# A change to a kernel

A Trainium2 kernel in Tile for eight cores. Each change is traced through the code before it is run; then its result is given, and at the end why.

## The inputs

From the reference program:

~~~python
kernel_name = 'mk_xattn_seq_d2_seqx_r4_cb2633'
~~~

The reference program's inputs, by name, type and shape, before any split over the cores:

~~~text
x: bfloat16 [32, 112, 512]
ctx_2048: bfloat16 [32, 375, 512]
mask_Bx1xSxS2_ff0: bfloat16 [32, 1, 112, 375]
L0_xattn_Wq: bfloat16 [512, 512]
L0_xattn_bq: bfloat16 [512]
L0_xattn_Wk: bfloat16 [512, 128]
L0_xattn_bk: bfloat16 [128]
L0_xattn_Wv: bfloat16 [512, 128]
L0_xattn_bv: bfloat16 [128]
L0_xattn_Wo: bfloat16 [512, 512]
L0_xattn_bo: bfloat16 [512]
L0_xattn_gamma: bfloat16 [512]
L0_xattn_beta: bfloat16 [512]
L1_xattn_Wq: bfloat16 [512, 512]
L1_xattn_bq: bfloat16 [512]
L1_xattn_Wk: bfloat16 [512, 128]
L1_xattn_bk: bfloat16 [128]
L1_xattn_Wv: bfloat16 [512, 128]
L1_xattn_bv: bfloat16 [128]
L1_xattn_Wo: bfloat16 [512, 512]
L1_xattn_bo: bfloat16 [512]
L1_xattn_gamma: bfloat16 [512]
L1_xattn_beta: bfloat16 [512]
~~~

## The kernel

This version passes the check below.

~~~python
from concourse import masks, mybir
B16 = mybir.dt.bfloat16
F32 = mybir.dt.float32
ALU = mybir.AluOpType
ACTF = mybir.ActivationFunctionType
ET = mybir.EngineType
NB, L, S, H = 4, 112, 375, 512
NC, SC = 3, 125
CSHIFT = 65.0
EPS = 1e-6
HL = L // 2
def input_shard_spec():
    return {
        "x": (("core_a", "core_b", "hbm"), None, None),
        "ctx_2048": (("core_a", "core_b", "hbm"), None, None),
        "mask_Bx1xSxS2_ff0": (("core_a", "core_b", "hbm"), None, None, None),
    }
def kernel(tc, ins, outs):
    nc = tc.nc
    out = outs[0]
    x_d, ctx_d, mask_d = ins["x"], ins["ctx_2048"], ins["mask_Bx1xSxS2_ff0"]
    W = [{k: ins[f"L{l}_xattn_{k}"] for k in ("Wq", "bq", "Wk", "bk", "Wv", "bv", "Wo", "bo", "gamma", "beta")}
         for l in range(2)]
    V, P, A, PE = nc.vector, nc.gpsimd, nc.scalar, nc.tensor
    with tc.sbuf_pool(name="res", bufs=1) as res, \
         tc.sbuf_pool(name="wk", bufs=2) as wk, \
         tc.sbuf_pool(name="pp", bufs=12) as ppool, \
         tc.psum_pool(name="ps_s", bufs=3) as ps_s, \
         tc.psum_pool(name="ps_m", bufs=2) as ps_m, \
         tc.manual_schedule(engines={ET.PE, ET.DVE, ET.Activation, ET.Pool}):
        ctx = [res.tile([128, NC, H], B16, name=f"ctx{b}") for b in range(NB)]
        xin = [res.tile([L, H], B16, name=f"xin{b}") for b in range(NB)]
        wq = [res.tile([128, 4, H], B16, name=f"wq{l}") for l in range(2)]
        wqp = [res.tile([128, 4, 4, 128], B16, name=f"wqp{l}") for l in range(2)]
        wkk = [res.tile([128, 4, 128], B16, name=f"wk{l}") for l in range(2)]
        wv = res.tile([128, 4, 2, 128], B16, name="wv")
        wo = [res.tile([128, 4, H], B16, name=f"wo{l}") for l in range(2)]
        brow = res.tile([10, 128], B16, name="brow")
        mrow = res.tile([NB, S], B16, name="mrow")
        vecs = {(k, l): res.tile([L, H], B16, name=f"{k}{l}b") for k in ("bo", "gamma", "beta") for l in range(2)}
        junk = res.tile([128, 512], B16, name="junk")
        def wview(a):
            return a[:, :].rearrange("(k p) n -> p k n", p=128)
        dq = nc.sync.dma_start
        cview = [ctx_d[b].rearrange("(c s) d -> s c d", s=SC) for b in range(NB)]
        dq(out=ctx[0][0:SC, 0, :], in_=cview[0][:, 0, :])
        A.dma_start(out=xin[0][:], in_=x_d[0])
        dq(out=wkk[0][:], in_=wview(W[0]["Wk"]))
        A.dma_start(out=wq[0][:], in_=wview(W[0]["Wq"]))
        for l in range(2):
            dq(out=brow[4 * l:4 * l + 4, :].rearrange("j (g d) -> j g d", d=16),
               in_=W[l]["bq"][:].rearrange("(g j d) -> j g d", j=4, d=16))
            dq(out=brow[8 + l:9 + l, :], in_=W[l]["bv"][:].unsqueeze(0))
        dq(out=mrow[:], in_=mask_d[:, 0, 0, :])
        dq(out=ctx[0][0:SC, 1:3, :], in_=cview[0][:, 1:3, :])
        for l in range(2):
            dq(out=wv[:, :, l, :], in_=wview(W[l]["Wv"]))
        dq(out=ctx[1][0:SC], in_=cview[1])
        dq(out=xin[1][:], in_=x_d[1])
        def load_wo(l):
            v = W[l]["Wo"][:, :].rearrange("(g j d) n -> g d j n", j=4, d=16)
            for g in range(8):
                dq(out=wo[l][16 * g:16 * g + 16, :, :], in_=v[g])
        load_wo(0)
        for k in ("bo", "gamma", "beta"):
            dq(out=vecs[k, 0][:], in_=W[0][k][:].partition_broadcast(L))
        for b in (2, 3):
            dq(out=ctx[b][0:SC], in_=cview[b])
            dq(out=xin[b][:], in_=x_d[b])
            if b == 2:
                dq(out=wkk[1][:], in_=wview(W[1]["Wk"]))
        dq(out=wq[1][:], in_=wview(W[1]["Wq"]))
        load_wo(1)
        for k in ("bo", "gamma", "beta"):
            dq(out=vecs[k, 1][:], in_=W[1][k][:].partition_broadcast(L))
        V.memset(junk[:], 0.0)
        A.preload_act_table(ACTF.Exp)
        ident = res.tile([128, 128], B16, name="ident")
        masks.make_identity(nc, ident[:])
        eo = res.tile([128, 2], F32, name="eo")
        ctxT = res.tile([128, 4, NB * NC, 128], B16, name="ctxT")
        K = res.tile([128, 2, NB, 2, NC, 128], B16, name="K")
        P.memset(ctxT[:, :, :, SC:128], 0.0)
        P.memset(K[:, :, :, :, :, SC:128].rearrange("p l b e c s -> p (l b e c) s"), 0.0)
        mhalf = res.tile([L, 1], F32, name="mhalf")
        P.memset(mhalf[:], -0.5)
        Vp = [res.tile([SC, NC, 2, 8, 32], B16, name=f"Vp{b}") for b in range(NB)]
        Q = [[res.tile([128, 4, L], B16, name=f"Q{l}{b}") for b in range(NB)] for l in range(2)]
        resid = [[res.tile([L, H], B16, name=f"r{l}{b}") for b in range(NB)] for l in range(2)]
        x1 = [res.tile([L, H], B16, name=f"x1{b}") for b in range(NB)]
        O = [[res.tile([128, 448], B16, name=f"O{l}{b}") for b in range(NB)] for l in range(2)]
        Rc = res.tile([128, 16, 2, 7], F32, name="Rc")
        bT = res.tile([128, 10], F32, name="bT")
        bvT = [res.tile([128, L], B16, name=f"bvT{l}") for l in range(2)]
        bobc = [res.tile([L, H], F32, name=f"bobc{l}") for l in range(2)]
        emb = res.tile([SC, NC, NB], B16, name="emb")
        emf = res.tile([SC, NC, NB], F32, name="emf")
        pieces = [(0, 0, L), (1, 0, L), (2, 0, L), (3, 0, HL), (3, HL, HL)]
        mine = [res.tile([n, H], B16, name=f"mine{i}") for i, (_, _, n) in enumerate(pieces)]
        every = [res.tile([n, 8, H], B16, name=f"every{i}") for i, (_, _, n) in enumerate(pieces)]
        wt = ps_m.tile([128, 448], F32, name="warm", tag="misc")
        for _ in range(5):
            PE.matmul(out=wt[:], lhsT=junk[:, 0:128], rhs=junk[:, 0:448], start=True, stop=True)
        idv = ident[:, :].rearrange("p (a e d) -> p a e d", e=2, d=16)
        for e in range(2):
            V.tensor_reduce(out=eo[:, e:e + 1], in_=idv[:, :, e, :], op=ALU.add, axis=mybir.AxisListType.XY)
        lowq = []
        def pop():
            if lowq:
                lowq.pop(0)()
        def flush():
            while lowq:
                pop()
        def mt(shape, dt, name):
            return ps_m.tile(shape, dt, name=name, tag="misc")
        def perm(l, j, eng):
            src = wq[l][:].rearrange("p k (g j d) -> p k g j d", j=4, d=16)[:, :, :, j, :]
            dst = wqp[l][:].rearrange("p k j (g d) -> p k j g d", d=16)[:, :, j, :, :]
            if eng is A:
                A.copy(out=dst, in_=src)
            else:
                eng.tensor_copy(out=dst, in_=src)
        def ctx_tr(m, b, c, i):
            for k in range(4):
                PE.transpose(out=m[:, i, k, 0:SC], in_=ctx[b][0:SC, c, 128 * k:128 * k + 128],
                             identity=ident[0:SC, 0:SC])
        def t_T(b, cs):
            m = mt([128, len(cs), 4, 128], B16, "mct")
            for i, c in enumerate(cs):
                ctx_tr(m, b, c, i)
            V.tensor_copy(out=ctxT[:, :, b * NC + cs[0]:b * NC + cs[-1] + 1, 0:SC].rearrange("p k c s -> p c k s"),
                          in_=m[:, :, :, 0:SC])
            pop()
        def kmm(dst, l, b, c0, c1):
            for k in range(4):
                PE.matmul(out=dst, lhsT=wkk[l][:, k, :], rhs=ctxT[:, k, b * NC + c0:b * NC + c1, 0:SC],
                          start=(k == 0), stop=(k == 3))
        def t_K(l, b):
            m = mt([128, NC, SC], F32, "mk")
            kmm(m[:], l, b, 0, NC)
            ks = wk.tile([128, 1], F32, name="ks")
            kj = wk.tile([128, 75], F32, name="kj")
            V.tensor_scalar(out=kj[:], in0=m[:].rearrange("p c (a f) -> p (c a) f", f=5)[:, :, 2],
                            scalar1=1.0 / 75, scalar2=0.0, op0=ALU.mult, op1=ALU.add, accum_out=ks[:])
            pop()
            kc = wk.tile([128, NC, SC], B16, name="kc")
            V.tensor_scalar(out=kc[:], in0=m[:], scalar1=ks[:], scalar2=None, op0=ALU.subtract)
            pop()
            for e, eng in ((0, V), (1, P)):
                eng.tensor_scalar(out=K[:, l, b, e, :, 0:SC], in0=kc[:], scalar1=eo[:, e:e + 1], scalar2=None,
                                  op0=ALU.mult)
        def t_V(b, l):
            m = mt([128, NC, 128], F32, "mv")
            for c in range(NC):
                for k in range(4):
                    PE.matmul(out=m[:, c], lhsT=ctxT[:, k, b * NC + c, :], rhs=wv[:, k, l, :],
                              start=(k == 0), stop=(k == 3))
            for c in range(NC):
                V.tensor_scalar(out=Vp[b][:, c, l, :, 0:16], in0=m[0:SC, c].rearrange("p (g d) -> p g d", d=16),
                                scalar1=emf[:, c, b:b + 1], scalar2=None, op0=ALU.mult)
                pop()
        def em_fill(b):
            for c in range(NC):
                P.tensor_copy(out=Vp[b][:, c, :, :, 16:32].rearrange("p l g d -> p (l g) d"),
                              in_=emb[:, c, b:b + 1].unsqueeze(2).to_broadcast([SC, 16, 16]))
        def x_tr(m, src):
            for k in range(4):
                PE.transpose(out=m[:, k, :], in_=src[:, 128 * k:128 * k + 128], identity=ident[0:L, 0:L])
        xts = {}
        def t_xT(l, b):
            m = mt([128, 4, L], B16, "mxt")
            x_tr(m, xin[b] if l == 0 else x1[b])
            xt = wk.tile([128, 4, L], B16, name="xt")
            V.tensor_copy(out=xt[:], in_=m[:])
            pop()
            xts[l, b] = xt
        def qmm(m, l, xt, j):
            for k in range(4):
                PE.matmul(out=m, lhsT=wqp[l][:, k, j, :], rhs=xt[:, k, :], start=(k == 0), stop=(k == 3))
        def qev(l, b, m, j0, j1):
            V.tensor_tensor(out=Q[l][b][:, j0:j1, :], in0=m,
                            in1=bT[:, 4 * l + j0:4 * l + j1].unsqueeze(2).to_broadcast([128, j1 - j0, L]),
                            op=ALU.add)
        def t_Q(l, b):
            xt = xts.pop((l, b))
            m = mt([128, 4, L], F32, "mq")
            for j in range(4):
                qmm(m[:, j, :], l, xt, j)
            qev(l, b, m[:], 0, 4)
            pop()
        def t_BO(l):
            m = mt([L, H], F32, "mbo")
            for j in range(4):
                PE.matmul(out=m[:], lhsT=bvT[l][:], rhs=wo[l][:, j, :], start=(j == 0), stop=(j == 3))
            V.tensor_tensor(out=bobc[l][:], in0=m[:], in1=vecs["bo", l][:], op=ALU.add)
        def t_resid0(b):
            P.tensor_tensor(out=resid[0][b][:], in0=xin[b][:], in1=bobc[0][:], op=ALU.add)
        def t_OP(l, b, r0, n, dst, last=False):
            flush()
            m = mt([n, H], F32, "mo")
            PE.matmul(out=m[:], lhsT=ident[0:L, r0:r0 + n], rhs=resid[l][b][:], start=True, stop=False)
            for j in range(4):
                if n == L:
                    lhsT = O[l][b][:, L * j:L * j + L]
                else:
                    o = 224 * (r0 // HL) + HL * j
                    lhsT = O[l][b][:, o:o + HL]
                PE.matmul(out=m[:], lhsT=lhsT, rhs=wo[l][:, j, :], start=False, stop=(j == 3))
            st = wk.tile([n, 6], F32, name="st")
            V.bn_stats(out=st[:], in_=m[:])
            mv = wk.tile([n, 2], F32, name="mvv")
            rs = wk.tile([n, 1], F32, name="rs")
            t = wk.tile([n, H], F32, name="t")
            def ln1():
                V.bn_aggr(out=mv[:], in_=st[:])
                P.tensor_scalar(out=rs[:], in0=mv[:, 1:2], scalar1=EPS, scalar2=None, op0=ALU.add)
                P.tensor_tensor(out=rs[:], in0=rs[:], in1=mhalf[0:n], op=ALU.pow)
            def ln2():
                V.scalar_tensor_tensor(out=t[:], in0=m[:], scalar=mv[:, 0:1], in1=vecs["gamma", l][0:n, :],
                                       op0=ALU.subtract, op1=ALU.mult)
                if last:
                    V.scalar_tensor_tensor(out=dst[:], in0=t[:], scalar=rs[:, 0:1], in1=vecs["beta", l][0:n, :],
                                           op0=ALU.mult, op1=ALU.add)
                else:
                    P.tensor_scalar(out=t[:], in0=t[:], scalar1=rs[:, 0:1], scalar2=None, op0=ALU.mult)
                    P.tensor_tensor(out=dst[:], in0=t[:], in1=vecs["beta", l][0:n, :], op=ALU.add)
            lowq.extend([ln1, ln2])
            if last:
                flush()
        def t_resid1(b):
            P.tensor_tensor(out=resid[1][b][:], in0=x1[b][:], in1=bobc[1][:], op=ALU.add)
        units = [(l, b, h, c) for l in range(2) for b in range(NB) for h in range(2) for c in range(NC)]
        NU = len(units)
        pt = {}
        def by_rows(l, b):
            return l == 1 and b == 3
        def scores(u):
            l, b, h, c = units[u]
            sa = [ps_s.tile([128, 2, 512], F32, name="sc", tag="sc") for _ in range(2)]
            for e in range(2):
                for r in range(4):
                    rows = slice(32 * r, 32 * r + 32)
                    if by_rows(l, b):
                        rhs = Q[l][b][rows, :, HL * h:HL * h + HL]
                    else:
                        rhs = Q[l][b][rows, 2 * h:2 * h + 2, :]
                    PE.matmul(out=sa[r // 2][:, r % 2, 224 * e:224 * e + 224], lhsT=K[rows, l, b, e, c, :], rhs=rhs,
                              start=True, stop=True, tile_position=(32 * r, 0), skip_group_check=True)
            return sa
        def exps(u, sa):
            pt[u] = []
            for i in range(2):
                p = ppool.tile([SC, 2, 448], B16, name="pt", tag="pt")
                A.activation(out=p[:], in_=sa[i][0:SC, :, 0:448], func=ACTF.Exp, bias=-CSHIFT, scale=0.25)
                pt[u].append(p)
        d1s = {}
        def av(g):
            l, b, h, _ = units[3 * g]
            t = mt([128, 448], F32, "nd")
            for c in range(NC):
                p = pt.pop(3 * g + c)
                for e in range(2):
                    for q in range(4):
                        PE.matmul(out=t[32 * q:32 * q + 32, 224 * e:224 * e + 224],
                                  lhsT=Vp[b][:, c, l, 2 * q + e, :], rhs=p[q // 2][:, q % 2, 224 * e:224 * e + 224],
                                  start=(c == 0 and e == 0), stop=(c == 2), tile_position=(0, 32 * q),
                                  skip_group_check=True)
            d1 = wk.tile([128, 2, 7, 32], F32, name="d1")
            V.transpose(out=d1[:].rearrange("p e m k -> p (e m k)"), in_=t[:])
            d1s[g] = d1
        def norm(g):
            l, b, h, _ = units[3 * g]
            d1 = d1s.pop(g)
            ot = wk.tile([128, 7, 2, 16], B16, name="ot")
            lowq.extend([
                lambda: V.reciprocal(out=Rc[:, g], in_=d1[:, :, :, 16]),
                lambda: V.tensor_tensor(out=ot[:].rearrange("p m e d -> p e m d"), in0=d1[:, :, :, 0:16],
                                        in1=Rc[:, g].unsqueeze(3).to_broadcast([128, 2, 7, 16]), op=ALU.mult),
                lambda: V.transpose(out=O[l][b][:, 224 * h:224 * h + 224],
                                    in_=ot[:].rearrange("p m e d -> p (m e d)")),
            ])
        bg = {i: [] for i in range(NU + 1)}
        bg[0] += [(t_V, 0, 0)]
        bg[1] += [(t_T, 1, (0, 1))]
        bg[2] += [(em_fill, 1), (t_T, 1, (2,))]
        bg[3] += [(t_K, 0, 1), (t_xT, 0, 1)]
        bg[4] += [(t_Q, 0, 1), (t_V, 1, 0)]
        bg[5] += [(t_BO, 0)] + [(t_resid0, b) for b in range(NB)]
        for b in range(1, 8):
            o, l = 6 * b, b // 4
            nl, nb = (b + 1) // 4, (b + 1) % 4
            pl, pb = (b - 1) // 4, (b - 1) % 4
            bg[o + 1] += [(t_OP, pl, pb, 0, L, x1[pb] if pl == 0 else mine[pb])]
            if b < 7:
                if nl == 0:
                    bg[o] += [(t_T, nb, (0, 1))]
                    bg[o + 1] = [(t_T, nb, (2,))] + bg[o + 1]
                    bg[o + 2] += [(em_fill, nb)]
                bg[o + 2] += [(t_K, nl, nb), (t_xT, nl, nb)]
                bg[o + 3] += [(t_Q, nl, nb)]
                bg[o + 4] += [(t_V, nb, nl)]
            if l == 1:
                bg[o + 5] += [(t_resid1, b - 4)]
        bg[18] = [(t_BO, 1)] + bg[18]
        for j in range(4):
            bg[13 + j] += [(perm, 1, j, P)]
        bg[47] += [(t_OP, 1, 3, 0, HL, mine[3], True)]
        sends = {24 + 6 * (i + 1) + 4: i for i in range(3)}
        def warm(n):
            for _ in range(n):
                PE.matmul(out=wt[:], lhsT=junk[:, 0:128], rhs=junk[:, 0:448], start=True, stop=True)
        pm = ps_s.tile([128, 2, 4, 256], B16, name="p0", tag="sc")
        pk = ps_s.tile([128, 2, 512], F32, name="p1", tag="sc")
        px = ps_s.tile([128, 2, 4, 256], B16, name="p2", tag="sc")
        ctx_tr(pm, 0, 0, 0)
        A.copy(out=ctxT[:, :, 0, 0:SC], in_=pm[:, 0, :, 0:SC])
        for k in range(4):
            PE.transpose(out=px[:, 0, k, 0:L], in_=xin[0][:, 128 * k:128 * k + 128], identity=ident[0:L, 0:L])
        xt0 = wk.tile([128, 4, L], B16, name="xt")
        V.tensor_copy(out=xt0[:], in_=px[:, 0, :, 0:L])
        kmm(pk[:, 0, 0:SC], 0, 0, 0, 1)
        ks0 = wk.tile([128, 1], F32, name="ks")
        kj0 = wk.tile([128, 75], F32, name="kj")
        V.tensor_scalar(out=kj0[:, 0:25], in0=pk[:, 0, 0:SC].rearrange("p (a f) -> p a f", f=5)[:, :, 2],
                        scalar1=1.0 / 25, scalar2=0.0, op0=ALU.mult, op1=ALU.add, accum_out=ks0[:])
        def kev0(c, src):
            for e in range(2):
                V.tensor_scalar(out=K[:, 0, 0, e, c, 0:SC], in0=src, scalar1=ks0[:], scalar2=eo[:, e:e + 1],
                                op0=ALU.subtract, op1=ALU.mult)
        kev0(0, pk[:, 0, 0:SC])
        warm(4)
        mb = mt([128, 10], B16, "mb")
        PE.transpose(out=mb[:], in_=brow[:], identity=ident[0:10, 0:10])
        mm = mt([SC, NC, 4], B16, "mm")
        for c in range(NC):
            PE.transpose(out=mm[:, c, :], in_=mrow[:, SC * c:SC * c + SC], identity=ident[0:4, 0:4])
        perm(0, 0, V)
        perm(0, 1, A)
        V.tensor_copy(out=bT[:], in_=mb[:])
        A.activation(out=emb[:], in_=mm[:], func=ACTF.Exp)
        pq = ps_s.tile([128, 2, 512], F32, name="p3", tag="sc")
        for j in range(2):
            qmm(pq[:, 0, L * j:L * j + L], 0, xt0, j)
        qev(0, 0, pq[:, 0, 0:2 * L].rearrange("p (j l) -> p j l", l=L), 0, 2)
        mc1 = mt([128, 1, 4, 128], B16, "mct")
        ctx_tr(mc1, 0, 1, 0)
        A.copy(out=ctxT[:, :, 1, 0:SC], in_=mc1[:, 0, :, 0:SC])
        mc2 = mt([128, 1, 4, 128], B16, "mct")
        ctx_tr(mc2, 0, 2, 0)
        V.tensor_copy(out=ctxT[:, :, 2, 0:SC], in_=mc2[:, 0, :, 0:SC])
        sa = scores(0)
        exps(0, sa)
        mk1 = mt([128, SC], F32, "mk1")
        kmm(mk1[:], 0, 0, 1, 2)
        mk2 = mt([128, SC], F32, "mk2")
        kmm(mk2[:], 0, 0, 2, 3)
        kev0(1, mk1[:])
        V.tensor_copy(out=emf[:], in_=emb[:])
        em_fill(0)
        perm(0, 2, P)
        perm(0, 3, P)
        kev0(2, mk2[:])
        def t_Q0b():
            m = mt([128, 2, L], F32, "mq0")
            for j in range(2):
                qmm(m[:, j, :], 0, xt0, 2 + j)
            qev(0, 0, m[:], 2, 4)
            for l in range(2):
                P.tensor_copy(out=bvT[l][:], in_=bT[:, 8 + l:9 + l].to_broadcast([128, L]))
        bg[0] = [(t_Q0b,)] + bg[0]
        groups = [list(range(8))]
        with tc.collective(replica_groups=groups, shared_outs=[e[:] for e in every], sems=5) as cc:
            sems = cc.sems
            def send(i):
                cc.remote_dma_broadcast_einops(every[i][:], mine[i][:], remote_sem=sems[i],
                                               repeat="R p f -> S p R f")
            for u in range(NU):
                nxt = scores(u + 1) if u + 1 < NU else None
                if u > 0:
                    exps(u, sa)
                sa = nxt
                if u % 3 == 0 and u > 0:
                    av(u // 3 - 1)
                    norm(u // 3 - 1)
                for t in bg[u]:
                    t[0](*t[1:])
                if u % 3 == 2:
                    flush()
                if u in sends:
                    send(sends[u])
            send(3)
            av(NU // 3 - 1)
            norm(NU // 3 - 1)
            flush()
            t_OP(1, 3, HL, HL, mine[4], True)
            send(4)
            for i in range(5):
                cc.wait_inc(sems[i], 16, acquire=[every[i][:]])
        ov = out.rearrange("(r b) l d -> b l r d", b=NB)
        for i, (b, r0, n) in enumerate(pieces):
            dq(out=ov[b][r0:r0 + n], in_=every[i][:])
~~~

## The check

Each version is built for the chip and then run in the instruction-level simulator with its race detector on. The run must end, and the outputs must be finite and agree with the reference within bounds. A version can fail by a data race, a semaphore race, a deadlock, NaN or inf, wrong values, a read of memory that it has not written, or a refusal by the build. The simulator fills memory that was never written with NaN and refuses most reads of bytes that still belong to an earlier tile. Tile gives a tile its slot at its first write; tiles of one tag take their slots in the order in which the code first writes them, while other ready work may be reordered; a deadlock over slots is found when the kernel is built.

## Change 1, to the kernel above

~~~diff
--- before.py
+++ after.py
@@ -281,31 +281,36 @@
             ])
         bg = {i: [] for i in range(NU + 1)}
         bg[0] += [(t_V, 0, 0)]
-        bg[1] += [(t_T, 1, (0, 1))]
-        bg[2] += [(em_fill, 1), (t_T, 1, (2,))]
-        bg[3] += [(t_K, 0, 1), (t_xT, 0, 1)]
-        bg[4] += [(t_Q, 0, 1), (t_V, 1, 0)]
-        bg[5] += [(t_BO, 0)] + [(t_resid0, b) for b in range(NB)]
+        bg[1] += [(t_T, 1, (0, 1)), (t_xT, 0, 1)]
+        bg[2] += [(em_fill, 1), (t_T, 1, (2,)), (t_Q, 0, 1)]
+        bg[3] += [(t_K, 0, 1)]
+        bg[4] += [(t_V, 1, 0)]
+        bg[5] += [(t_xT, 0, 2), (t_BO, 0)] + [(t_resid0, b) for b in range(NB)]
         for b in range(1, 8):
             o, l = 6 * b, b // 4
             nl, nb = (b + 1) // 4, (b + 1) % 4
+            ml, mb_ = (b + 2) // 4, (b + 2) % 4
             pl, pb = (b - 1) // 4, (b - 1) % 4
-            bg[o + 1] += [(t_OP, pl, pb, 0, L, x1[pb] if pl == 0 else mine[pb])]
             if b < 7:
                 if nl == 0:
                     bg[o] += [(t_T, nb, (0, 1))]
-                    bg[o + 1] = [(t_T, nb, (2,))] + bg[o + 1]
+                    bg[o + 1] += [(t_T, nb, (2,))]
                     bg[o + 2] += [(em_fill, nb)]
-                bg[o + 2] += [(t_K, nl, nb), (t_xT, nl, nb)]
-                bg[o + 3] += [(t_Q, nl, nb)]
-                bg[o + 4] += [(t_V, nb, nl)]
+                bg[o + 1] += [(t_Q, nl, nb)]
+                bg[o + 2] += [(t_K, nl, nb)]
+                bg[o + 5] += [(t_V, nb, nl)]
+                if b < 6:
+                    bg[o + 5] += [(t_xT, ml, mb_)]
+            bg[o + (4 if b < 7 else 1)] += [(t_OP, pl, pb, 0, L, x1[pb] if pl == 0 else mine[pb])]
             if l == 1:
-                bg[o + 5] += [(t_resid1, b - 4)]
+                bg[o + 3] += [(t_resid1, b - 4)]
         bg[18] = [(t_BO, 1)] + bg[18]
         for j in range(4):
             bg[13 + j] += [(perm, 1, j, P)]
-        bg[47] += [(t_OP, 1, 3, 0, HL, mine[3], True)]
-        sends = {24 + 6 * (i + 1) + 4: i for i in range(3)}
+        bg[46] += [(t_OP, 1, 3, 0, HL, mine[3], True)]
+        sends = {24 + 6 * (i + 1) + 5: i for i in range(2)}
+        sends[45] = 2
+        sends[47] = 3
         def warm(n):
             for _ in range(n):
                 PE.matmul(out=wt[:], lhsT=junk[:, 0:128], rhs=junk[:, 0:448], start=True, stop=True)
@@ -388,7 +393,6 @@
                     flush()
                 if u in sends:
                     send(sends[u])
-            send(3)
             av(NU // 3 - 1)
             norm(NU // 3 - 1)
             flush()
~~~

### Trace

1. The hunks, in order.
 - Hunk 1a: `bg[1]`..`bg[5]` are rewritten. `t_xT(0,1)` moves from 3 to 1, `t_Q(0,1)` from 4 to 2, and a new `t_xT(0,2)` stands in `bg[5]`. Touches pool tag `xt` (2 slots), tag `misc` (2 PSUM slots) and `Q[0][1]`.
 - Hunk 1b: the loop. `t_Q` goes from o+3 to o+1, `t_V` from o+4 to o+5, `t_xT` to o+5 two blocks ahead (`ml, mb_`), and `t_OP` from o+1 to o+4 (o+1 for b=7). Touches `xts`, `misc`, `x1`, `mine`, `Vp`, `lowq`.
 - Hunk 1c: `t_resid1` goes from o+5 to o+3.
 - Hunk 1d: the half `t_OP(1,3,0)` goes from 47 to 46. `sends` becomes {35:0, 41:1, 45:2, 47:3}.
 - Hunk 2: `send(3)` after the loop is removed.

2. Hunk 1a, keys and writers. `t_Q(0,1)` in `bg[2]` pops `xts[0,1]`, stored in `bg[1]`. It reads `wqp[0]`, whose four `perm(0, j, ...)` calls precede the unit loop, and `bT`, also copied earlier. `xin[1]` and `xin[2]` are written by DMAs in the loading part. `t_K(0,1)` in `bg[3]` reads `ctxT` columns written by `t_T` in `bg[1]` and `bg[2]`. `scores(6)` is issued at u=5 before `bg[5]`, and needs K (`bg[3]`) and Q (`bg[2]`). All are earlier in the code, so the dependencies point backwards.

3. Slots of `xt`. Is there a third live tile? `xt0` is last read by `t_Q0b` in `bg[0]`. Tile (0,1) lives from 1 to 2, and (0,2) from 5 until `t_Q(0,2)` in `bg[7]` (b=1, o+1). (0,3) is made in `bg[11]` and read in `bg[13]`. (1,0) is made in 17 and read in 19; (1,3) is made in 35 (b=5) and read in 37 (b=6). One tile is live at a time after the start. The guard `if b < 6` stops the series at (1,3), so no key is missing and none is left over.

4. Does `t_xT(1,b)` read `x1[b]` before it is written? `t_OP(0,0)` now stands in `bg[10]` and its `ln2` writes `x1[0]`, at latest by the flush at u=11; the read is in 17. `t_OP(0,1)` is in 16, flushed by 17, read in 23. `t_OP(0,2)` is in 22, read in 29. `t_OP(0,3)` is in 28 (b=4), flushed by 29, read in 35. Each write is issued at least six units before its reader.

5. `wqp[1]`: `perm(1, j, P)` stands in 13 to 16, and the first reader `t_Q(1,0)` in 19. `t_BO(1)` is prepended to `bg[18]`, which the new loop leaves empty for b=3 (nl=1). `bobc[1]` therefore exists at 18, and its first reader `t_resid1(0)` is in 27.

6. Scores of later blocks. For block b+1 the call is `scores(6b+6)` at u=6b+5, before `bg[o+5]`. K comes from o+2 and Q from o+1. For b=6: K(1,3) in 38, Q(1,3) in 37, scores at 41. The moved `t_V` at o+5 is first needed by `av` at u=6(b+1)+3, three units after the next block starts, so it too is early enough. `Vp[b][:, c, l, ...]` is separate for the two l, and `em_fill` at o+2 covers columns 16:32.

7. Does `t_OP` see a complete O? For b=1, `av(1)` and `norm(1)` are issued at u=6, and the `lowq` items are flushed by u=8. `t_OP` at 10 first calls `flush()`, which also drains `norm(2)` queued at u=9. `resid[0][*]` was written at 5. For layer 1: `t_resid1(0)` in 27 against `t_OP(1,0)` in 34; 33 against 40; 39 against 43; 45 against 46. The order holds everywhere.

8. The serious question: a `misc` slot deadlock. `t_OP` leaves its tile `m` live until `ln2`, which is deferred. With two slots and `m` holding one, a second new `misc` tile written before `ln2` would make TensorE wait for the first new tile's evacuation. What follows `t_OP` at o+4? In `bg[16]` only a `perm`, which takes no PSUM. At u=o+5, o+5 mod 3 is 2, so there is no `av`. `bg[o+5]` starts with `t_V`: tile `mv` takes the other slot, freed because the `nd` tile of o+3 was already read by `V.transpose`.

9. Inside `t_V` the evacuation loop runs three times, with `pop()` after each. `lowq` holds exactly [ln1, ln2], because `t_OP` flushed before extending it. The first pop issues `ln1`, the second `ln2`, the third finds nothing. So `ln2`, the last reader of `m`, is issued before `t_xT` asks for its tile `mxt`. Had `t_xT` come before `t_V`, there would be one pop after its evacuation and then `mv` with only `ln1` issued.

10. Does `ln2` itself hang? Its VectorE instruction reads `m`, `mv` and `vecs`. `mv` comes from `bn_aggr` in `ln1`, and the GpSimd work on `rs` waits for VectorE. The `mv` tile's matmuls do not wait for `ln2`. No cycle.

11. Other `t_OP` positions. b=6: `bg[40]`, then `t_V(3,1)` in 41 pops both, with no `t_xT`. b=7: `bg[43]` is alone, `bg[44]` is empty, and the flush at u=44 issues both before `av(14)` at u=45. `bg[46]` has `last=True`, so `flush()` runs at once and `m` is released in order; `av(15)` after the loop then finds slots.

12. The half `t_OP` at 46. It reads `O[1][3][:, 0:224]`, since n is HL and r0 is 0. That half is written by `norm(14)`, queued at u=45 after units 42..44; `t_OP` flushes it first. Rows 0..55 belong to h=0 because `by_rows(1,3)` slices `HL * h`. `norm(15)` later writes columns 224:448 only. Moving one unit earlier is safe.

13. Sends. `mine[0]`: `t_OP` at 34, `ln2` issued in the `t_V` of 35, and `send(0)` at the end of u=35. `mine[1]`: 40, then 41. `mine[2]`: 43, flushed at 44, sent at 45. `mine[3]`: written within `bg[46]`, sent at 47. `mine[4]`: `send(4)` after the final `t_OP`. The remote copies therefore follow their writers in code, and Tile tracks those accesses.

14. Hunk 2: is any index sent twice or never? The dict gives 0, 1, 2, 3 once each, plus `send(4)`. The five `wait_inc(sems[i], 16, ...)` still meet one send per semaphore on every core, in the same order. No crossbar DMA transpose appears, so the hang the Trainium skill (debugging hangs) describes, transposes beside remote writes, has no first party here.

15. `lowq` in o..o+2 without `t_OP`'s flush: `norm` queues three items at u=o; `t_T`, `t_Q` and `t_K` pop some, and u=o+2 flushes. For b=3 with no `t_T`, `t_Q` pops one and `t_K` two. `d1` and `ot` (2 slots each) are therefore drained before the next `norm` at o+3.

16. Remaining: `mb_` and `ml` shadow nothing used later (`mb` is assigned anew). Operands and shapes are unchanged. `ps_s` and `ppool` traffic keep their order.

17. Weighing: no read precedes its writer, each slot of a two-slot tag has its last reader issued before the second later tile, and the sends match the waits. The riskiest access is `mxt` in `bg[o+5]` reusing the slot of `t_OP`'s `m`; it closes on the `pop()` inside `t_V`'s loop over c, which issues `ln2` first. The forecast is that the version passes.

Verdict before the run: it passes the check (chance of passing: 90 in 100).

### Result

The version passed the check.

## Why change 1 passed

A near version read memory that it had not written, or went out of bounds:

~~~text
concourse.bass_interp.WorkerFailure: Worker process crashed during simulation: 2 (exit code 1), 3 (exit code 1), 4 (exit code 1), 5 (exit code 1), 7 (exit code 1), 8 (exit code 1)
Worker 2 raised RuntimeError: Attempt to read data for sbuf tensor r13_212 (id: 56) accessed memory that's uninitialized
(The other workers' errors are in this exception's `raised`, and on stderr.)
~~~

From that version to this one:

~~~diff
--- before.py
+++ after.py
@@ -304,5 +304,5 @@
             bg[o + (4 if b < 7 else 1)] += [(t_OP, pl, pb, 0, L, x1[pb] if pl == 0 else mine[pb])]
             if l == 1:
-                bg[o + 5] += [(t_resid1, b - 4)]
+                bg[o + 3] += [(t_resid1, b - 4)]
         bg[18] = [(t_BO, 1)] + bg[18]
         for j in range(4):
~~~

The tightest place is `resid[1][3]`. Its reader, `bg[46] += [(t_OP, 1, 3, 0, HL, mine[3], True)]`, was moved one unit earlier. That call starts its PSUM sum with a matmul whose rhs is `resid[l][b][:]`. The only writer is `t_resid1(3)`. For b = 7, o is 42, so `bg[o + 3] += [(t_resid1, b - 4)]` puts the writer in `bg[45]`, one unit before the reader.

In the near version `bg[o + 5]` put it in `bg[47]`, behind the matmul in `bg[46]`. The message names sbuf tensor `r13_212`, and `name=f"r{l}{b}"` gives `r13` for l = 1, b = 3. It reports a read of uninitialized memory, which this order gives. The message does not print the reading instruction; that it is the first matmul of `t_OP` is likely.

The rule comes from the code and the message: code order fixes which write a read can depend on, and a later write cannot supply it. The other blocks keep their order even with o+5: 29 against 34, 35 against 40, 41 against 43. In the starting kernel both calls stood in `bg[47]`, with `t_resid1` appended first by the loop.

The other moved reads hold too: `x1[b]` is written no later than the flush at 11, 17, 23 and 29 and read in 17, 23, 29 and 35.

On a chip. No chip run of this version is shown, and a pass in the simulator leaves that open.

The trace in hindsight. The forecast was right. Step 7 decided it, with "45 against 46": its list 27/34, 33/40, 39/43, 45/46 recounts correctly, and the last pair is the one the near version broke. Step 17 named the `misc` slot of `mxt` as the riskiest access instead; that slot order does hold, since `t_V` pops three times before `t_xT`, but the near version shows the `resid[1][3]` margin of one unit was the place that could break. The reverse order of step 9 is not run. The pass settles the slot orders of steps 8 to 11 when the kernel is built, and the orders of steps 12 and 13 in the simulator only.

To carry over. When a change moves a consumer earlier in a hand-written unit schedule, compute the slot of each producer for the last block as well, because a uniform offset that is early enough for the other blocks can land after a consumer placed separately.
